# A change to a kernel

A Trainium2 kernel in raw Bass. Each change is traced through the code before it is run; then its result is given, and at the end why.

## The inputs

From the reference program:

~~~python
kernel_name = 'mk_flamingo_gated_d2_seqx_r4_5016f5'
~~~

The reference program's inputs, by name, type and shape:

~~~text
x: float32 [8, 256, 512]
ctx_2048: float32 [8, 256, 512]
g_xattn: float32 [2]
g_ffn: float32 [2]
L0_xattn_Wh: float32 [4, 128, 128]
L0_xattn_wg_w: float32 [512, 512]
L0_xattn_wo_w: float32 [512, 512]
L0_xattn_gn_gamma: float32 [512]
L0_xattn_gn_beta: float32 [512]
L0_ffn_W_up: float32 [512, 512]
L0_ffn_W_down: float32 [512, 512]
L0_ffn_W_gate: float32 [8, 512]
L0_ffn_W_expert: float32 [512, 512]
L1_ffn_w_gate: float32 [512, 64]
L1_ffn_w_shared_up: float32 [512, 256]
L1_ffn_w_shared_down: float32 [128, 512]
L1_ffn_w_up: float32 [64, 512, 128]
L1_ffn_w_down: float32 [64, 64, 512]
~~~

## The kernel

This version passes the check below. Parts that the changes do not touch are left out, as marked.

~~~python
from contextlib import ExitStack
import numpy as np
import concourse.bass as bass
from concourse import mybir
F32 = mybir.dt.float32
BF16 = mybir.dt.bfloat16
U32 = mybir.dt.uint32
ALU = mybir.AluOpType
ACT = mybir.ActivationFunctionType
AX = mybir.AxisListType
P = 128
NB, S, D = 8, 256, 512
T = S // P
NT = NB * T
KC = D // P
# ... lines 16 to 24 left out
SH = 128
# ... lines 26 to 42 left out
def build(nc, io, out):
# ... lines 44 to 50 left out
    with ExitStack() as outer:
        def sem(name):
            return outer.enter_context(nc.semaphore(name))
        def sb(name, shape, dt=F32, ctx=outer):
            return ctx.enter_context(nc.sbuf_tensor(name, shape, dt))
# ... lines 56 to 66 left out
        with ExitStack() as mid:
# ... lines 68 to 73 left out
            wsu = sb("wsu", [P, KC, 2 * SH], ctx=mid)
# ... lines 75 to 90 left out
            banks = mid.enter_context(nc.psum_tensor("banks", [P, 2 * KC, D], F32))
# ... lines 92 to 134 left out
def setup_and_scores(nc, io, outer, mid, v):
# ... lines 136 to 139 left out
    sb = lambda n, s, d=F32: mid.enter_context(nc.sbuf_tensor(n, s, d))
    put, banks = v["put"], v["banks"]
    mask = put("mask", [P, T, H0, S], 0)
    cT = [put(f"a_cT{u}", [P, KC, S], 8 + 4 * u) for u in range(2)]
# ... lines 144 to 152 left out
    gates = sb("gates", [P, 4])
# ... lines 154 to 171 left out
    v.update(a_done=at_done, a_stored=stored, a_q_mm=q_mm, a_tanh=tg_done, a_consts=consts_ok, a_const=pool_c, a_v_ok=v_ok)
    def sync(sp):
# ... lines 174 to 180 left out
        def load_ctx(b, u):
            sp.dma_start(cT[u][:, :, :], io["ctxT"][bass.ds(b, 1), :, :].rearrange("o p (k s) -> (o p) k s", k=KC)).then_inc(cT_in[u], 16)
# ... lines 183 to 192 left out
        sp.dma_start(gates[:, :], io["gates"]).then_inc(gates_in, 16)
# ... lines 194 to 233 left out
    def scalar(act):
        act.preload_act_table(ACT.Exp)
        act.wait_ge(gram_mm, 1)
        nc.scalar.activation(gram[:, :, :], pX[:, 0:H0 * P].rearrange("p (h e) -> p h e", h=H0), ACT.Copy).then_inc(gram_ok, 1)
        A = nc.scalar.activation
        def turned(i, u, c):
# ... lines 240 to 242 left out
            A(xnT[u][:, :, :], pX[:, :].rearrange("p (k s) -> p k s", k=KC), ACT.Copy).then_inc(xT_ok, 1)
        def valued(i, u):
            act.wait_ge(v_mm, at(i, u))
            A(val[u][:, :, :], pY[:, :].rearrange("p (t d) -> p t d", t=T), ACT.Copy).then_inc(v_ok, 1)
        def queried(i, u):
            act.wait_ge(q_mm, at(i, u))
            A(qT[:, :, :], pX[:, :].rearrange("p (k s) -> p k s", k=KC), ACT.Copy).then_inc(q_ok, 1)
        turned(0, 0, 0)
        act.wait_ge(gates_in, 16)
        A(tg_x[:, :], gates[:, 0:2], ACT.Tanh).then_inc(tg_done, 1)
        A(tg_f[:, :], gates[:, 2:4], ACT.Tanh).then_inc(tg_done, 1)
# ... lines 254 to 263 left out
    def vector(dve):
# ... lines 265 to 300 left out
        for j, part in enumerate(computed):
            dve.wait_ge(sc_chain, 2 + j)
            nc.vector.scalar_tensor_tensor(out=part(mask), in0=part(AT), scalar=-1.0, in1=part(AT), op0=ALU.mult, op1=ALU.max).then_inc(at_done, 1)
        for j, part in enumerate(computed):
            dve.wait_ge(at_done, 1 + j)
            nc.vector.tensor_scalar(part(AT), part(mask), 1.0, None, ALU.max).then_inc(at_done, 1)
        dve.wait_ge(at_done, 4)
    def tensor(pe):
        mm = nc.tensor.matmul
# ... lines 310 to 312 left out
        for h in range(H0):
            last = mm(pX[:, h * P:(h + 1) * P], whT[:, h, :], whT[:, h, :], start=True, stop=True)
        last.then_inc(gram_mm, 1)
        pe.wait_ge(zero_set, 1)
        for k in range(3):
            mm(pS[k][:, :], zeros[:, 0:P], zeros[:, :], start=True, stop=False, skip_group_check=True)
# ... lines 319 to 326 left out
        def values(i, u):
# ... lines 328 to 331 left out
            for t in range(T):
                for h in range(H0):
                    last = mm(pY[:, t * D + h * P:t * D + (h + 1) * P], cT[u][:, h, t * P:(t + 1) * P], wh[:, h, :], start=True, stop=True)
            last.then_inc(v_mm, 1)
        def queries(i, u):
            pe.wait_ge(xT_ok, at(i, u))
            for h in range(H0):
                last = mm(pX[:, h * S:(h + 1) * S], gram[:, h, :], xnT[u][:, h, :], start=True, stop=True)
            last.then_inc(q_mm, 1)
        def scores(i, u):
            for h in range(H0):
                mm(pS[h // 2][:, (h % 2) * S:(h % 2 + 1) * S], cT[u][:, h, 0:P], qT[:, h, :], start=False, stop=False, skip_group_check=True)
                last = mm(pS[2][:, h * P:(h + 1) * P], cT[u][:, h, P:S], qT[:, h, P:S], start=False, stop=False, skip_group_check=True)
# ... lines 345 to 363 left out
        for k in range(3):
            last = mm(pS[k][:, :], zeros[:, 0:P], zeros[:, :], start=False, stop=True, skip_group_check=True)
# ... lines 366 to 368 left out
F.out0+0 T.S0+1 T.sum1a+2 T.sum1b+2 F.stats+0 T.V4+2 F.norm+0 T.V5+2 T.V6+2 T.Q7+2 F.out1+0 T.S1+1 T.sum1c+2 F.gateA+0 T.add0+2 F.turnA+0 F.turnB+0
R.x0+3 T.S2+1 T.V7+2 T.Z1+2 T.A1+2 R.acc+2 T.add1+2 T.cT+1 F.next+0 F.gateB+0 T.S3+1 T.P0+1 R.stats+2 F.x1a+0 R.keep+2 T.S4+1 T.M0+1 F.x1b+0 T.Q0+1
R.turnA+2 R.norm+2 F.stats2+0 R.turnB+2 F.norm2+0 T.Q1+1 T.V0+1 F.turn2A+0 F.turn2B+0 R.gates+2 T.S5+1 R.top+2 F.best+0 F.mix+0 R.x1+3 T.S6+1 F.upA+0
T.S7+1 F.upB+0 T.Q2+1 F.weight+0 T.P1+1 F.expert0+0 F.expert1+0 R.slots+2 T.sum0a+1 R.x2+3 T.M1+1 R.weigh+2 T.Q3+1 F.down0+0 F.keys+0 R.pos+2 R.x3+3
T.Q4+1 F.down1+0 T.Q5+1 T.sum0b+1 T.sum0c+1 T.V1+1 T.V2+1 F.stats3+0 T.Z0+1 T.V3+1 F.norm3+0 T.A0+1 T.Q6+1
""".split()]
STEPS = 7
ENDING = [(u.split("/")[0], int(u.split("/")[1])) for u in """
F.out0/7 R.x0/4 T.S0/6 F.out1/7 T.sum1a/5 F.stats/7 T.add0/5 T.S1/6 F.norm/7 F.gateA/7 T.Q7/5 T.cT/6 T.sum1b/5 F.turnA/7 T.V4/5 T.sum1c/5 T.V5/5
T.S2/6 F.turnB/7 F.gateB/7 T.S3/6 T.P0/6 T.Z1/5 T.V6/5 R.x1/4 T.V7/5 T.S4/6 T.add1/5 T.A1/5 T.M0/6 R.stats/5 F.x1a/7 T.Q0/6 F.x1b/7 T.Q1/6 R.norm/5
# ... lines 379 to 389 stand in the diff
LB = NB - 1
LATE = (3, 4, 5, 6)
UPS = tuple(c for c in range(NB) if c not in LATE)
RELEASES = {
    "F.out0": ("n_ok", 2, 1), "F.out1": ("n_ok", 2, 2), "F.turnA": ("yT_ok", 2, 1), "F.turnB": ("yT_ok", 2, 2),
    "F.gateA": ("zT_ok", 2, 1), "F.gateB": ("zT_ok", 2, 2), "F.x1a": ("x1_ok", 2, 1), "F.x1b": ("x1_ok", 2, 2),
    "F.turn2A": ("x2T_ok", 2, 1), "F.turn2B": ("x2T_ok", 2, 2), "F.mix": ("mix_ok", 2, 2),
    "F.upA": ("uT_ok", 2, 1), "F.upB": ("uT_ok", 2, 2), "F.expert0": ("e_ok", 2, 1), "F.expert1": ("e_ok", 2, 2),
    "F.down0": ("x2_ok", 2, 1), "F.down1": ("x2_ok", 2, 2),
    "T.M0": ("mrow_ok", 2, 1), "T.M1": ("mrow_ok", 2, 2), "T.Z0": ("sums_ok", 2, 1), "T.Z1": ("sums_ok", 2, 2),
    "R.turnA": ("x4T_ok", 2, 1), "R.turnB": ("x4T_ok", 2, 2), "R.gates": ("mark_ok", 1, 1), "R.pos": ("route_ok", 1, 1),
    "L.M1": ("mrow_ok", 2, 2), "L.Z0": ("sums_ok", 2, 1), "L.V4": ("sums_ok", 2, 2),
# ... lines 402 to 411 stand in the diff
    units[units.index(("F.gateA", 0))] = ("G.gateA", 0)
    units[units.index(("F.gateB", 0))] = ("G.gateB", 0)
    units.insert(units.index(("F.out1", 0)) + 1, ("G.second", 0))
    early = {("F.x1b", 0): (("G.out0", 1), ("G.out1", 1)), ("F.weight", 0): (("F.stats", 1), ("F.norm", 1)),
             ("F.norm3", 0): (("F.turnA", 1), ("F.turnB", 1), ("F.gateA", 1))}
    moved = [(f"F.{n}", 1) for n in ("out0", "out1", "stats", "norm", "turnA", "turnB", "gateA")]
    units = [u for unit in units if unit not in moved for u in (unit, *early.get(unit, ()))]
    return [("G.first", 0)] + units + ENDING
SCHEDULE = schedule()
def occupants():
    placed, holder, last, kept, lent = {}, [None] * (NW + 1), -1, None, False
    free = lambda old, c: (RELEASES[old][0], RELEASES[old][1] * c + RELEASES[old][2])
    for name, b in SCHEDULE:
# ... lines 425 to 427 left out
        elif name == "L.S7b":
            holder[0:2] = [(name, b)] * 2
            last, lent = NW - 1, False
        elif name in RELEASES:
            if (name, b) in CHOSEN:
                slot = CHOSEN[name, b]
# ... lines 434 to 441 left out
            if name == "L.V4":
                kept = (name, b)
        elif name in ("T.A1", "L.A1"):
            kept = None
    return placed
def quad_holders():
    held, lent, waits = ("n_ok", 4), None, {}
    for name, b in SCHEDULE:
        if name in PIECES:
            i, _, _, halved = PIECES[name]
            waits[name, b] = lent if halved else held
            if halved:
                lent = ("mx_ok", 8 * b + i + 1)
            else:
                held = ("mx_ok", 8 * b + i + 1)
# ... lines 457 to 474 left out
def main_loop(nc, io, outer, mid, v):
    sem = lambda n: outer.enter_context(nc.semaphore(n))
    sb = lambda n, s, d=F32: mid.enter_context(nc.sbuf_tensor(n, s, d))
    ident, ident16, ones32, ones16, before16 = (v[n] for n in "ident ident16 ones32 ones16 before16".split())
    mhalf, iota_e, place_e, tg_x, tg_f, AT = (v[n] for n in "mhalf iota_e place_e tg_x tg_f AT".split())
    wg, wo, wupT, wdnT, wmix, wg1, wsu, wsd = (v[n] for n in "wg wo wupT wdnT wmix wg1 wsu wsd".split())
# ... lines 481 to 483 left out
    put, banks, at_done, stored, consts_ok = (v[n] for n in "put banks a_done a_stored a_consts".split())
# ... lines 485 to 489 left out
    acc = [put(f"r_acc{u}", [P, T, D], 64 + 4 * u) for u in range(2)]
# ... lines 491 to 494 left out
    norm = put("f_norm", [P, T, D], 93)
# ... lines 496 to 498 left out
    cT = put("b_cT", [P, KC, S], 109)
    rsum = put("t_rsum", [P, D], 113)[:, :]
    nrT = [put(f"r_nrT{b}", [P, KC, S], 81 + 4 * b) for b in range(len(UPS) - 1)]
# ... lines 502 to 518 left out
    raw = [t[:, 0:2, :].rearrange("p k s -> p (k s)") for t in nrT + [normRT]]
    stR, mvR, vepsR, rstdR = sb("r_st", [P, T, 6]), sb("r_mv", [P, T, 2]), sb("r_veps", [P, T]), sb("r_rstd", [P, T])
    top = sb("r_top", [P, T, 8])
# ... lines 522 to 536 left out
    def bank(name, b):
        return work[WORK[name, b][0]]
# ... lines 539 to 541 left out
    W = {}
# ... lines 543 to 553 left out
        W[name] = sem("b_" + name)
# ... lines 555 to 569 left out
    def sync(sp):
# ... lines 571 to 573 left out
        def t_values(b):
            since(sp, W["pv_mm"], 8 * b)
            sp.dma_start(cT[:, :, :], io["ctxT"][b, :, :].rearrange("p (k s) -> p k s", k=KC)).then_inc(W["cT_in"], 16)
# ... lines 577 to 597 left out
        def r_acc(b):
            sp.wait_ge(W["x3_ok"], 2 * b + 2)
            sp.dma_start(acc_d[b * T:(b + 1) * T, :, :].rearrange("t p d -> p t d"), acc[b % 2][:, :, :]).then_inc(W[f"accst{b % 2}"], 16)
# ... lines 601 to 603 left out
        def shared_rows(b):
            sp.wait_ge(W["x1_ok"], 2 * NB)
            sp.wait_ge(W["nr_kept"], 16 * (UPS[-2] + 1))
            for k, c in enumerate(UPS[:-1]):
                sp.dma_start(nrT[k][:, :, :], nrT_d[c, :, :].rearrange("p (k s) -> p k s", k=KC)).then_inc(W["nr_in"], 16)
# ... lines 609 to 613 left out
    def gpsimd(pool):
# ... lines 615 to 624 left out
            def stage(b):
                pool.wait_ge(W["f_var"], nth_norm(b, k))
                g_.tensor_tensor(rstdF[:, :], vepsF[:, :], mhalf[:, :], ALU.pow).then_inc(W["f_rstd_ok"], 1)
# ... lines 628 to 632 left out
            def stage(b):
                pool.wait_ge(W["r_var"], last(b, t))
                g_.tensor_tensor(rstdR[:, t:t + 1], vepsR[:, t:t + 1], mhalf[:, t:t + 1], ALU.pow).then_inc(W["r_rstd_ok"], 1)
# ... lines 636 to 655 left out
        def add(g):
            def stage(b):
                pool.wait_ge(W["att_ok"], 2 * b + g + 1)
                since(pool, W[f"accst{b % 2}"], 16 * (b // 2))
                g_.tensor_tensor(acc[b % 2][:, g, :], xs[b % 2][:, g, :], att[:, :], ALU.add).then_inc(W["x3_ok"], 1)
# ... lines 661 to 666 left out
            def stage(b):
                if n == 0:
                    pool.wait_ge(W["route_ok"], b + 1)
                    if b == 0:
                        pool.wait_ge(W["xs_zero"], 16 * PAIRS)
                per = T * TOPK // 4
                for j in range(n * per, (n + 1) * per):
                    send_row(b, j // TOPK, j % TOPK)
            return stage
        def last_rows(t, first, end):
            def stage(b):
                pool.wait_ge(W["route_ok"], last(b, t))
                for k in range(first, end):
                    send_row(b, t, k)
            return stage
        steps({"R.stats": r_rsqrt, "F.stats": f_rsqrt(1), "F.stats2": f_rsqrt(2), "F.stats3": f_rsqrt(3),
               "T.add0": add(0), "T.add1": add(1), "T.sum0a": sum_up(0, 1), "T.sum0b": sum_up(0, 2), "T.sum0c": sum_up(0, 3),
               "L.sum0a": sum_up(0, 1), "L.sum0b": sum_up(0, 2), "L.sum0c": sum_up(0, 3),
               "T.sum1a": sum_up(1, 1), "T.sum1b": sum_up(1, 2), "T.sum1c": sum_up(1, 3),
               "R.x0": send_rows(0), "R.x1": send_rows(1), "R.x2": send_rows(2), "R.x3": send_rows(3),
               "L.stats0": last_rsqrt(0), "L.stats1": last_rsqrt(1),
               "L.rows0a": last_rows(0, 0, 4), "L.rows0b": last_rows(0, 4, TOPK), "L.rows1": last_rows(1, 0, TOPK)})
    def scalar(act):
        A = nc.scalar.activation
        act.wait_ge(consts_ok, 5)
        def f_affine(half):
            def stage(b):
                if b == 0:
                    act.wait_ge(v["gate_in"], 16 * 3)
                act.wait_ge(W["nT_mm"], 2 * b + half + 1)
                p = halves(bank(f"F.turn{'AB'[half]}", b))
                for j in range(2):
                    k = 2 * half + j
                    done = A(hT[:, k, :], p[:, j, :], ACT.Identity, bias=beta[:, k:k + 1], scale=gamma[:, k:k + 1])
                done.then_inc(W["yT_ok"], 1)
            return stage
        def f_turn2(half):
            def stage(b):
                act.wait_ge(W["x2T_mm"], 2 * b + half + 1)
                A(normT[:, 2 * half:2 * half + 2, :], halves(bank(f"F.turn2{'AB'[half]}", b)), ACT.Copy).then_inc(W["x2T_ok"], 1)
            return stage
        def f_best(b):
            act.wait_ge(W["gap_ok"], b + 1)
            p = halves(bank("F.mix", b))
            for t in range(T):
                done = A(p[:, t, 0:1], m8[:, t, 0:1], ACT.Exp, bias=m8[:, t, 1:2], scale=-1.0)
            done.then_inc(W["egap_ok"], 1)
        def f_up(half):
            def stage(b):
                act.wait_ge(W["up_mm"], 2 * b + half + 1)
                A(hT[:, 2 * half:2 * half + 2, :], halves(bank(f"F.up{'AB'[half]}", b)), ACT.Relu).then_inc(W["uT_ok"], 1)
            return stage
        def rows_of(g):
            def stage(b):
                act.wait_ge(W["mT_mm"], 2 * b + g + 1)
                A(mrow[g][:, :], bank(f"{'TL'[b == LB]}.M{g}", b)[:, :].bitcast(BF16)[:, 0:D], ACT.Copy).then_inc(W["mrow_ok"], 1)
            return stage
        def exps(s):
            g, n = s // KC, s % KC
            def stage(b):
                e = 8 * b + s
                since(act, W["pv_mm"], e - NP + 1)
                before = 2 * b + g - 1
                since(act, W["sum_ok"], 3 * before + (1, 1, 2, 3)[n])
                act.wait_ge(W["st_mm"], e + 1)
                A(probs[s % NP][:, :, :], quad[:, :, :], ACT.Exp, scale=SCALE1).then_inc(W["exp_ok"], 1)
            return stage
        def last_exps(n):
            def stage(b):
                act.wait_ge(W["pv_mm"], 8 * b - NP + n + 1)
                if n >= KC:
                    act.wait_ge(W["sum_ok"], 3 * nth_sum(b, 0) + (1, 1, 2, 3)[n - KC])
                act.wait_ge(W["st_mm"], 8 * b + n + 1)
                A(probs[n % NP][:, :, :], quad[:, :, :], ACT.Exp, scale=SCALE1).then_inc(W["exp_ok"], 1)
            return stage
        def keep(g):
            def stage(b):
                act.wait_ge(W["pv_mm"], 8 * b + 4 * g + 4)
                since(act, W["x3_ok"], 2 * b + g)
                A(att[:, :], pV[:, :], ACT.Copy).then_inc(W["kept_ok"], 1)
            return stage
        def r_turn(half):
            def stage(b):
                act.wait_ge(W["x4T_mm"], 2 * b + half + 1)
                since(act, W["nr_kept"], 16 * b)
                A(normRT[:, 2 * half:2 * half + 2, :], halves(bank(f"R.turn{'AB'[half]}", b)), ACT.Copy).then_inc(W["x4T_ok"], 1)
            return stage
        def r_exps(part):
            def stage(b):
                each, ts, n = tiles(b, part)
                act.wait_ge(W["top_ok"], n)
                A(etop[:, ts, :], top[:, ts, :], ACT.Exp, scale=-1.0).then_inc(W["etop_ok"], 1)
                act.wait_ge(W["etop_ok"], 2 * n - 1)
                A(etop[:, ts, :], etop[:, ts, :], ACT.Identity, bias=ones32[:, 0:1]).then_inc(W["etop_ok"], 1)
            return stage
        def last_turn(t):
            def stage(b):
                act.wait_ge(W["x4T_mm"], 2 * b + t + 1)
                act.wait_ge(W["nr_kept"], 16 * b)
                A(normRT[:, :, t * P:(t + 1) * P], bank(f"L.turn{t}", b)[:, :].rearrange("p (k s) -> p k s", k=KC), ACT.Copy).then_inc(W["x4T_ok"], 1)
# ... lines 767 to 772 left out
        def clearing(stage, when):
            def both(b):
                stage(b)
                if when(b) and fills:
                    clear(*fills.pop(0))
            return both
        stages = {"F.turnA": f_affine(0), "F.turnB": f_affine(1), "F.turn2A": f_turn2(0), "F.turn2B": f_turn2(1), "F.best": f_best,
                  "F.upA": f_up(0), "F.upB": f_up(1), "T.M0": rows_of(0), "T.M1": rows_of(1), "T.V3": keep(0), "T.V7": keep(1),
                  "R.turnA": r_turn(0), "R.turnB": r_turn(1), "R.pos": r_exps(None),
                  "L.M0": rows_of(0), "L.M1": rows_of(1), "L.V3": keep(0), "L.K1": keep(1),
                  "L.V7": lambda b: keep(1)(b) if b == LB else None}
        for t in range(T):
            stages[f"L.turn{t}"] = last_turn(t)
            stages[f"L.pos{t}"] = r_exps(t)
        for s in range(NG * KC):
            stages[f"T.Q{s}"] = exps(s)
            stages[f"L.Q{s}"] = last_exps(s)
        for name in ("F.turnA", "F.turnB", "F.turn2A", "F.turn2B", "F.best", "F.upA", "F.upB"):
            stages[name] = clearing(stages[name], lambda b: b > 0)
        for name in ["T.M0", "T.M1"] + [f"T.Q{s}" for s in range(NG * KC)]:
            stages[name] = clearing(stages[name], lambda b: b < 2)
# ... lines 794 to 803 stand in the diff
        V = nc.vector
        done = {"f": 0, "t": 0, "r": 0}
        dve.wait_ge(v["a_tanh"], 2)
        dve.wait_ge(consts_ok, 5)
        def link(stream, ins):
            s = W[stream + "_chain"]
            done[stream] += 1
            ins.then_inc(s, 1)
            dve.wait_ge(s, done[stream])
        def moments(stream, st, mv, veps, ok):
# ... lines 814 to 823 left out
        def f_norm(b):
# ... lines 825 to 827 left out
            for t in range(T):
                V.tensor_scalar(norm[:, t, :], out_bank(t, b)[:, :], mvF[:, t, 0:1], rstdF[:, t:t + 1],
                                ALU.subtract, ALU.mult).then_inc(W["n_ok"], 1)
        def f_gate(half):
            def stage(b):
                dve.wait_ge(W["yT_ok"], 2 * b + half + 1)
                dve.wait_ge(W["gate_mm"], 2 * b + half + 1)
                V.scalar_tensor_tensor(out=zT[:, 2 * half:2 * half + 2, :], in0=halves(quad[:, G - 1 - half, :] if b == 0 else bank(f"F.gate{'AB'[half]}", b)), scalar=0.0,
                                       in1=hT[:, 2 * half:2 * half + 2, :], op0=ALU.max, op1=ALU.mult).then_inc(W["zT_ok"], 1)
            return stage
        def f_res1(t):
            def stage(b):
                dve.wait_ge(W["x1_mm"], 2 * b + t + 1)
                if t == 0:
                    dve.wait_ge(W["x_in"], 16 * (b + 1))
                V.scalar_tensor_tensor(out=xs[b % 2][:, t, :], in0=bank(f"F.x1{'ab'[t]}", b)[:, :], scalar=tg_x[:, 0:1],
                                       in1=xin[:, t, :], op0=ALU.mult, op1=ALU.add).then_inc(W["x1_ok"], 1)
# ... lines 845 to 851 left out
        def f_norm2(b):
            dve.wait_ge(W["f_rstd_ok"], nth_norm(b, 2))
            for t in range(T):
                V.tensor_scalar(norm[:, t, :], xs[b % 2][:, t, :], mvF[:, t, 0:1], rstdF[:, t:t + 1],
                                ALU.subtract, ALU.mult).then_inc(W["x2n_ok"], 1)
        def f_best(b):
            dve.wait_ge(W["lg_mm"], b + 1)
            p = halves(bank("F.mix", b))
# ... lines 860 to 862 left out
        def f_weight(b):
            dve.wait_ge(W["egap_ok"], b + 1)
            x, p = xs[b % 2], halves(bank("F.mix", b))
# ... lines 866 to 871 left out
        def f_expert(t):
            def stage(b):
                x = xs[b % 2]
                dve.wait_ge(W["ex_mm"], 2 * b + t + 1)
                V.scalar_tensor_tensor(out=x[:, t, MIX:D], in0=bank(f"F.expert{t}", b)[:, 0:D - MIX], scalar=rw[:, t:t + 1],
                                       in1=x[:, t, MIX:D], op0=ALU.mult, op1=ALU.add).then_inc(W["e_ok"], 1)
            return stage
        def f_down(t):
            def stage(b):
                x = xs[b % 2]
                dve.wait_ge(W["dn_mm"], 2 * b + t + 1)
                dve.wait_ge(W["mix_ok"], 2 * b + t + 1)
                dve.wait_ge(W["e_ok"], 2 * b + t + 1)
                V.scalar_tensor_tensor(out=x[:, t, :], in0=bank(f"F.down{t}", b)[:, :], scalar=tg_f[:, 0:1], in1=x[:, t, :],
                                       op0=ALU.mult, op1=ALU.add).then_inc(W["x2_ok"], 1)
# ... lines 887 to 898 left out
        def maxima(n):
            g, m = n // KC, n % KC
            def stage(b):
                dve.wait_ge(W["s_mm"], 8 * b + n + 1)
                if m == 0:
                    since(dve, W["nmp_ok"], 2 * b + g - 1)
                V.tensor_reduce(nmx[g][:, m, :], quad[:, :, :], axis=AX.X, op=ALU.max, negate=True).then_inc(W["mx_ok"], 1)
            return stage
        def last_maxima(name):
            i, n, qs, halved = PIECES[name]
            g, m = n // KC, n % KC
            def stage(b):
                dve.wait_ge(W["s_mm"], 8 * b + i + 1)
                V.tensor_reduce(nmx[g][:, m, qs], (pair_b if halved else quad)[:, :, :], axis=AX.X, op=ALU.max, negate=True).then_inc(W["mx_ok"], 1)
            return stage
        def parts(g):
            def stage(b):
                dve.wait_ge(W["mx_ok"], 8 * b + (KC * (g + 1) if b < LB else (5, 13)[g]))
                dve.wait_ge(W["zero_ok"], 1)
                since(dve, W["mT_mm"], 2 * b + g)
                link("t", V.tensor_copy(nmp[:, :, :, 0], nmx[g][:, :, :]))
                link("t", V.tensor_tensor(nmr[:, 0, :, :], nmx[g][:, :, :], nmp[:, :, :, 0], ALU.subtract))
                link("t", V.tensor_copy(nmp[:, :, :, 1], nmr[:, 0, :, :]))
                link("t", V.tensor_tensor(nmr[:, 1, :, :], nmr[:, 0, :, :], nmp[:, :, :, 1], ALU.subtract))
                V.tensor_copy(nmp[:, :, :, 2], nmr[:, 1, :, :]).then_inc(W["nmp_ok"], 1)
            return stage
        def attended(g):
            def stage(b):
# ... lines 927 to 930 left out
                z = bank(f"{'TL'[b == LB]}.Z{g}" if by_pool(b, g) else f"L.V{KC * g}", b)
# ... lines 932 to 941 left out
        def last_add(g):
            def stage(b):
                dve.wait_ge(W["att_ok"], 2 * b + g + 1)
                dve.wait_ge(W[f"accst{b % 2}"], 16 * (b // 2))
                V.tensor_tensor(acc[b % 2][:, g, :], xs[b % 2][:, g, :], att[:, :], ALU.add).then_inc(W["x3_ok"], 1)
# ... lines 947 to 954 left out
            def stage(b):
                dve.wait_ge(W["x3_ok"], 2 * b + t + 1)
                link("r", V.bn_stats(stR[:, t, :], acc[b % 2][:, t, :]))
                link("r", V.bn_aggr(mvR[:, t, :], stR[:, t, :]))
                V.tensor_scalar(vepsR[:, t:t + 1], mvR[:, t, 1:2], LN_EPS, None, ALU.add).then_inc(W["r_var"], 1)
# ... lines 960 to 963 left out
            def stage(b):
                dve.wait_ge(W["r_rstd_ok"], last(b, t))
                if t == 0:
                    dve.wait_ge(W[f"xscat{b % 2}"], 16 * T * TOPK * (b // 2))
                    dve.wait_ge(W["x4T_mm"], 2 * b)
                V.tensor_scalar(normR[b % 2][:, t, 0:D], acc[b % 2][:, t, :], mvR[:, t, 0:1], rstdR[:, t:t + 1],
                                ALU.subtract, ALU.mult).then_inc(W["x4n_ok"], 1)
                if t == 0:
                    next_tokens(b)
# ... lines 973 to 982 left out
        def r_top(part):
            def stage(b):
# ... lines 985 to 988 left out
                gates = lambda t: bank("R.gates", b) if part is None else bank(f"L.gates{t}", b)
# ... lines 990 to 1038 left out
            def stage(b):
                each, ts, n = tiles(b, part)
                dve.wait_ge(W["etop_ok"], 2 * n)
                link("r", V.reciprocal(sig[:, ts, :], etop[:, ts, :]))
                link("r", V.tensor_reduce(wsum[:, 0, ts], sig[:, ts, 0:TOPK], axis=AX.X, op=ALU.add))
                link("r", V.reciprocal(wsum[:, 1, ts], wsum[:, 0, ts]))
                for t in each:
                    V.tensor_scalar(comb_all[:, b * T + t, :], sig[:, t, 0:TOPK], wsum[:, 1, t:t + 1], tg_f[:, 1:2], ALU.mult, ALU.mult)
            return stage
        stages = {"G.gateA": f_gate(0), "G.gateB": f_gate(1), "F.stats": f_stats, "F.norm": f_norm, "F.stats2": f_stats2, "F.norm2": f_norm2, "F.best": f_best, "F.weight": f_weight,
                  "F.stats3": f_stats3, "F.norm3": f_norm3, "T.P0": parts(0), "T.P1": parts(1), "T.A0": attended(0), "T.A1": attended(1),
                  "R.stats": r_stats, "R.norm": r_norm, "R.top": r_top(None), "R.slots": r_slots(None), "R.weigh": r_weigh(None),
                  "L.P0": parts(0), "L.P1": parts(1), "L.A0": attended(0), "L.A1": attended(1)}
        for t in range(T):
# ... lines 1053 to 1057 left out
            stages[f"L.stats{t}"] = last_stats(t)
            stages[f"L.norm{t}"] = last_norm(t)
            stages[f"L.top{t}"] = r_top(t)
            stages[f"L.slots{t}"] = r_slots(t)
            stages[f"L.weigh{t}"] = r_weigh(t)
        for n in range(KC * NG):
            stages[f"T.S{n}"] = maxima(n)
        for name in PIECES:
            stages[name] = last_maxima(name)
        steps(stages)
    def tensor(pe):
        mm, tr = nc.tensor.matmul, nc.tensor.transpose
        def open_bank(name, b):
            k, before = WORK[name, b]
            if before:
                pe.wait_ge(W[before[0]], before[1])
            return work[k]
# ... lines 1075 to 1085 left out
        def by_rows(dst, lhs, w, t, ready=None, first=0):
            for k in range(KC):
                if ready and k % 2 == 0:
                    pe.wait_ge(ready, first + k // 2)
                ins = mm(dst, lhs[:, k, t * P:(t + 1) * P], w[:, k, :], start=(k == 0), stop=(k == KC - 1))
            return ins
        def by_features(dst, w, rhs, half, ready=None, first=0):
            for j in range(2):
                o = 2 * half + j
                for k in range(KC):
                    if ready and j == 0 and k % 2 == 0:
                        pe.wait_ge(ready, first + k // 2)
                    ins = mm(dst[:, j * S:(j + 1) * S], w[:, k, o * P:(o + 1) * P], rhs[:, k, :], start=(k == 0), stop=(k == KC - 1))
            return ins
        def f_out(s):
            def stage(b):
# ... lines 1102 to 1107 left out
                dst = quad[:, s, :] if b == 1 else open_bank(f"F.out{s}", b)
                for h in range(H0):
                    for t in range(T):
                        ins = mm(dst[:, h * P:(h + 1) * P], AT[:, t, h, s * P:(s + 1) * P],
# ... lines 1112 to 1114 left out
        def f_turn(half):
            def stage(b):
                transposes(open_bank(f"F.turn{'AB'[half]}", b), norm, half, W["n_ok"], 2 * b + 1).then_inc(W["nT_mm"], 1)
            return stage
        def f_gate(half):
            def stage(b):
                if half == 0:
                    pe.wait_ge(W["xnT_in"], 16 * (b + 1))
                by_features(open_bank(f"F.gate{'AB'[half]}", b), wg, xnT, half).then_inc(W["gate_mm"], 1)
# ... lines 1124 to 1130 left out
        def f_x1(t):
            def stage(b):
                if b == 0:
                    pe.wait_ge(v["wo_in"], 16)
                by_rows(open_bank(f"F.x1{'ab'[t]}", b)[:, :], zT, wo, t, W["zT_ok"], 2 * b + 1).then_inc(W["x1_mm"], 1)
            return stage
        def f_turn2(half):
            def stage(b):
                transposes(open_bank(f"F.turn2{'AB'[half]}", b), norm, half, W["x2n_ok"], 2 * b + 1).then_inc(W["x2T_mm"], 1)
            return stage
        def f_mix(b):
            if b == 0:
                pe.wait_ge(v["ffn_in"], 16 * 3)
            dst = halves(open_bank("F.mix", b))
# ... lines 1145 to 1147 left out
        def f_up(half):
            def stage(b):
                if b == 0:
                    pe.wait_ge(v["ffn_in"], 16 * 3)
                by_features(open_bank(f"F.up{'AB'[half]}", b), wupT, normT, half, W["x2T_ok"], 2 * b + 1).then_inc(W["up_mm"], 1)
            return stage
        def f_expert(t):
            def stage(b):
                pe.wait_ge(W["x2T_ok"], 2 * b + 2)
                by_rows(open_bank(f"F.expert{t}", b)[:, 0:D - MIX], normT, wmix[:, :, D // 2:EX], t).then_inc(W["ex_mm"], 1)
            return stage
        def f_down(t):
            def stage(b):
                by_rows(open_bank(f"F.down{t}", b)[:, :], hT, wdnT, t, W["uT_ok"], 2 * b + 1).then_inc(W["dn_mm"], 1)
            return stage
        def scores(n):
            g, m = n // KC, n % KC
            def stage(b):
                if m == 0:
                    pe.wait_ge(W["q_ok"], 2 * b + g + 1)
                if n == 0:
                    pe.wait_ge(W[f"key_in{b % 2}"], 16 * (b // 2 + 1))
                open_quad(f"T.S{n}", b)
                for q in range(G):
                    r = slice(q * HD, (q + 1) * HD)
                    ins = mm(quad[:, q, :], qry[b % 2][r, g, m * P:(m + 1) * P], key[b % 2][r, g, :], start=True, stop=True)
                ins.then_inc(W["s_mm"], 1)
            return stage
        def last_scores(name):
            i, n, qs, halved = PIECES[name]
            g, m = n // KC, n % KC
            def stage(b):
                if n in (0, KC):
                    pe.wait_ge(W["q_ok"], 2 * b + g + 1)
                if i == 0:
# ... lines 1183 to 1188 stand in the diff
                open_quad(name, b)
                dst = pair_b if halved else quad
                for q in range(qs.start, qs.stop):
                    r = slice(q * HD, (q + 1) * HD)
                    ins = mm(dst[:, q - qs.start, :], qry[b % 2][r, g, m * P:(m + 1) * P], key[b % 2][r, g, :], start=True, stop=True)
                ins.then_inc(W["s_mm"], 1)
            return stage
        def last_weighted(s):
            g, n = s // KC, s % KC
            def stage(b):
# ... lines 1199 to 1201 left out
                z = open_bank(f"L.V{s}", b) if n == 0 else bank(f"L.V{KC * g}", b)
                for q in range(G):
                    r = (g * G + q) * HD
                    mm(pV[q * HD:(q + 1) * HD, :], cT[:, n, r:r + HD], probs[s % NP][:, q, :], start=(n == 0), stop=(n == KC - 1))
                for q in range(G):
                    ins = mm(z[q * HD:(q + 1) * HD, :], ones32[:, :], probs[s % NP][:, q, :], start=(n == 0), stop=(n == KC - 1))
                ins.then_inc(W["pv_mm"], 1)
            return stage
        def rows_of(g):
            def stage(b):
                pe.wait_ge(W["nmp_ok"], 2 * b + g + 1)
                dst = open_bank(f"{'TL'[b == LB]}.M{g}", b)[:, :].bitcast(BF16)
                for m in range(KC):
                    ins = tr(dst[:, m * P:(m + 1) * P], nmp[:, m, :, :].rearrange("p h k -> p (h k)"), ident16[:, :])
                ins.then_inc(W["mT_mm"], 1)
            return stage
        def shifted(s):
            g, n = s // KC, s % KC
            def stage(b):
                if n == 0:
                    pe.wait_ge(W["mrow_ok"], 2 * b + g + 1)
                open_quad(f"{'TL'[b == LB]}.Q{s}", b)
                for q in range(G):
                    r = slice(q * HD, (q + 1) * HD)
                    mm(quad[:, q, :], key[b % 2][r, g, n * P:(n + 1) * P], qry[b % 2][r, g, :], start=True, stop=False)
                for q in range(G):
                    r = slice(q * HD, q * HD + 3)
                    ins = mm(quad[:, q, :], ones16[r, :], mrow[g][r, :], start=False, stop=True)
                ins.then_inc(W["st_mm"], 1)
            return stage
        def weighted(s):
            g, n = s // KC, s % KC
            def stage(b):
                pe.wait_ge(W["exp_ok"], 8 * b + s + 1)
                if s == 0:
                    pe.wait_ge(W["cT_in"], 16 * (b + 1))
                if n == 0:
                    since(pe, W["kept_ok"], 2 * b + g)
                for q in range(G):
                    r = (g * G + q) * HD
                    ins = mm(pV[q * HD:(q + 1) * HD, :], cT[:, n, r:r + HD], probs[s % NP][:, q, :], start=(n == 0), stop=(n == KC - 1))
                ins.then_inc(W["pv_mm"], 1)
            return stage
        def sums(g):
            def stage(b):
                dst = open_bank(f"{'TL'[b == LB]}.Z{g}", b)
                pe.wait_ge(W["sum_ok"], 3 * nth_sum(b, g) + 3)
                for q in range(G):
                    ins = mm(dst[q * HD:(q + 1) * HD, :], ones32[:, :], psum0[:, q, :], start=True, stop=True)
                ins.then_inc(W["z_mm"], 1)
            return stage
        def r_turn(half):
            def stage(b):
                if b == 0:
                    pe.wait_ge(v["route_in"], 16 * 3)
                transposes(open_bank(f"R.turn{'AB'[half]}", b), normR[b % 2], half, W["x4n_ok"], 2 * b + 1).then_inc(W["x4T_mm"], 1)
            return stage
        def r_gates(b):
            pe.wait_ge(W["x4T_ok"], 2 * b + 2)
            dst = open_bank("R.gates", b)
# ... lines 1262 to 1264 left out
        def last_turn(t):
            def stage(b):
                pe.wait_ge(W["x4n_ok"], 2 * b + t + 1)
                dst = open_bank(f"L.turn{t}", b)
                for k in range(KC):
                    ins = tr(dst[:, k * P:(k + 1) * P], normR[b % 2][:, t, k * P:(k + 1) * P], ident[:, :])
                ins.then_inc(W["x4T_mm"], 1)
            return stage
        def last_gates(t):
            def stage(b):
                pe.wait_ge(W["x4T_ok"], 2 * b + t + 1)
                by_rows(open_bank(f"L.gates{t}", b)[:, 0:E1], normRT, wg1, t).then_inc(W["gt_mm"], 1)
            return stage
        def last_pos(t):
            def stage(b):
                pe.wait_ge(W["m_ok"], last(b, t))
                dst = open_bank(f"L.pos{t}", b)
                mm(dst[:, 0:E1], before16[:, :], chosen16[:, t, :], start=True, stop=False)
                if t == 1:
                    mm(dst[:, 0:E1], ones16[:, :], chosen16[:, 0, :], start=False, stop=False)
                mm(dst[:, 0:E1], ones16[:, :], cum16[b % 2][:, :], start=False, stop=True).then_inc(W["pos_mm"], 1)
# ... lines 1286 to 1296 stand in the diff
            dst = open_bank("R.pos", b)
            for t in range(T):
                mm(dst[:, t * E1:(t + 1) * E1], before16[:, :], chosen16[:, t, :], start=True, stop=False)
                if t == 1:
                    mm(dst[:, t * E1:(t + 1) * E1], ones16[:, :], chosen16[:, 0, :], start=False, stop=False)
                ins = mm(dst[:, t * E1:(t + 1) * E1], ones16[:, :], cum16[b % 2][:, :], start=False, stop=True)
            ins.then_inc(W["pos_mm"], 1)
        stages = {"G.first": first_gate, "G.second": second_gate, "F.mix": f_mix, "T.M0": rows_of(0), "T.M1": rows_of(1), "T.Z0": sums(0), "T.Z1": sums(1),
                  "R.gates": r_gates, "R.pos": r_pos, "L.M0": rows_of(0), "L.M1": rows_of(1)}
        for t in range(T):
            c = "AB"[t]
            stages[f"F.out{t}"] = stages[f"G.out{t}"] = f_out(t)
            stages[f"F.turn{c}"] = f_turn(t)
            stages[f"F.gate{c}"] = f_gate(t)
            stages[f"F.x1{'ab'[t]}"] = f_x1(t)
            stages[f"F.turn2{c}"] = f_turn2(t)
            stages[f"F.up{c}"] = f_up(t)
            stages[f"F.expert{t}"] = f_expert(t)
            stages[f"F.down{t}"] = f_down(t)
            stages[f"R.turn{c}"] = r_turn(t)
            stages[f"L.turn{t}"] = last_turn(t)
# ... lines 1318 to 1324 stand in the diff
            stages[f"T.S{n}"] = scores(n)
            stages[f"T.Q{n}"] = stages[f"L.Q{n}"] = shifted(n)
            stages[f"T.V{n}"] = weighted(n)
        for name in PIECES:
            stages[name] = last_scores(name)
        steps(stages)
    v.update(W=W, quad=quad, work=work, pV=pV, xg=xg, eo=eo, xT=xT, e_acc=e_acc, diag=diag, shT=shT, raw=raw)
    return dict(sync=sync, gpsimd=gpsimd, scalar=scalar, vector=vector, tensor=tensor)
def ring_turns(banks, tiles, halves):
    fills = []
# ... lines 1335 to 1343 left out
    before = {f: (copied(*fills[i - banks]), halves * fills[i - banks][1] + fills[i - banks][2] + 1)
              for i, f in enumerate(fills) if i >= banks}
# ... lines 1346 to 1350 left out
def experts(nc, io, out, outer, mid, v):
# ... lines 1352 to 1355 left out
    sb = lambda n, s, d=F32: mid.enter_context(nc.sbuf_tensor(n, s, d))
    ident, comb_all = v["ident"], v["comb_all"]
    xs_d, y_d, acc_d, w_in = v["xs_d"], v["y_d"], v["acc_d"], v["w_in"]
    wu, wd, both = pair_weights(v)
# ... lines 1360 to 1364 left out
    W, xg, eo, xT, acc, diag, shT, wsd, raw, tg_f = (v[n] for n in "W xg eo xT e_acc diag shT wsd raw tg_f".split())
    xT = xT + [v["AT"]]
    lateT = [xT[(PAIRS - 3 + n // 2) % 3][:, n % 2, :, :] for n in range(len(LATE))]
    wsu, nrT_d = v["wsu"], v["nrT_d"]
# ... lines 1369 to 1372 left out
    slot_of, before = ring_turns(len(ring), HC, HT)
# ... lines 1374 to 1385 left out
    def sync(sp):
# ... lines 1387 to 1395 left out
        def load_acc():
            sp.wait_ge(W["shT_ok"], len(UPS))
# ... lines 1398 to 1400 left out
            sp.dma_start(acc[:, acc_slot(first):acc_slot(NT - 1) + 1, :], acc_d[first:NT, :, :].rearrange("i p d -> p i d")).then_inc(W["acc_in"], 16)
# ... lines 1402 to 1442 left out
    def scalar(act):
        A = nc.scalar.activation
        def turned(p, e):
            act.wait_ge(T_mm, HC * p + HT * e + 1)
            since(act, up_mm[e], p - 2)
            A(xT[p % 3][:, e, :, 0:P], ring[slot_of["turn", p, e, 0]][:, :].rearrange("p (k s) -> p k s", k=KC), ACT.Copy).then_inc(xA_ok, 1)
        def gated(p, e):
            act.wait_ge(up_mm[e], p + 1)
            since(act, h_ok, 2 * p - 1 + e)
            A(gate[e * HE:(e + 1) * HE, :], pU[e][(1 - e) * HE:(2 - e) * HE, 0:CAP], ACT.Silu).then_inc(gate_ok[e], 1)
        def evicted(p, t):
# ... lines 1454 to 1456 left out
            A(eo[p % OB][:, t, :], ring[slot_of["down", p, t, 0]][:, :], ACT.Copy).then_inc(oA_ok, 1)
# ... lines 1458 to 1460 left out
        def shared_silu(b):
            act.wait_ge(W["raw_ok"], b + 1)
            A(shT[:, UPS[b], :], raw[b][:, S:2 * S], ACT.Silu).then_inc(W["es_ok"], 1)
# ... lines 1464 to 1484 left out
        def late_silu(n):
            act.wait_ge(late_mm, n + 1)
            A(shT[:, LATE[n], :], pU[n % 2][:, S:2 * S], ACT.Silu).then_inc(late_act, 1)
# ... lines 1488 to 1490 left out
        for i in range(NT):
# ... lines 1492 to 1494 left out
            act.dma_start(out.rearrange("b (t p) d -> (b t) p d", p=P)[i, :, :], acc[:, acc_slot(i), :]).then_inc(out_st, 16)
        act.wait_ge(out_st, 16 * NT)
    def vector(dve):
# ... lines 1498 to 1555 left out
        for i in range(NT):
# ... lines 1557 to 1570 left out
            V.tensor_tensor(acc[:, acc_slot(i), :], acc[:, acc_slot(i), :], pD[i % HC][:, :], ALU.add).then_inc(part_ok, 1)
    def tensor(pe):
        mm, tr = nc.tensor.matmul, nc.tensor.transpose
# ... lines 1574 to 1588 left out
        def up(p, e):
# ... lines 1590 to 1608 left out
        for p in range(2):
            for e in range(2):
                transpose(p, e)
                if p == 0 and e == 1:
# ... lines 1613 to 1616 left out
                    pe.wait_ge(W["raw_ok"], len(UPS))
# ... lines 1618 to 1627 left out
        def halves(i):
            j = 2 * i
            u = j % (XB + OB)
            if i == 0:
                pe.wait_ge(W["shT_ok"], len(UPS))
# ... lines 1633 to 1667 left out
def kernel(x, ctx_2048, g_xattn, g_ffn, L0_xattn_Wh, L0_xattn_wg_w, L0_xattn_wo_w, L0_xattn_gn_gamma,
# ... lines 1669 to 1675 left out
    arrays = {
# ... lines 1677 to 1679 left out
        "gates": c(np.concatenate([np.tile(a(g_xattn)[None, :], (P, 1)), np.tile(a(g_ffn)[None, :], (P, 1))], axis=1)),
# ... lines 1681 to 1702 left out
~~~

## The check

Each version is built for the chip and then run in the instruction-level simulator with its race detector on. The run must end, and the outputs must be finite and agree with the reference within bounds. A version can fail by a data race, a semaphore race, a deadlock, NaN or inf, wrong values, a read of memory that it has not written, or a refusal by the build. The simulator fills memory that was never written with NaN and refuses most reads of bytes that still belong to an earlier tile.

## Change 1, to the kernel above

~~~diff
--- before.py
+++ after.py
@@ -379,11 +379,12 @@
 F.stats2/7 T.V0/6 R.turnA/5 R.turnB/5 T.V1/6 F.norm2/7 T.S5/6 F.turn2A/7 F.turn2B/7 R.gates/5 T.S6/6 F.keys/7 F.mix/7 R.top/5 F.best/7 T.S7/6 T.P1/6
 F.upA/7 T.Q2/6 F.weight/7 F.upB/7 F.expert0/7 T.Q3/6 T.M1/6 R.x2/4 R.weigh/5 F.expert1/7 T.sum0a/6 R.pos/5 T.V2/6 T.sum0b/6 T.Q4/6 R.keep/5 L.load/7 R.slots/5
 F.down0/7 T.sum0c/6 T.Q5/6 F.down1/7 T.Q6/6 T.V3/6 T.Z0/6 T.Q7/6 F.stats3/7 R.x3/4 F.norm3/7 T.A0/6 L.V4/6 L.S0/7 L.S1a/7 T.add0/6 R.x0/5 L.V5/6 L.S2/7 L.S1b/7
-L.V6/6 R.x1/5 L.S3/7 L.V7/6 T.cT/7 L.more/7 L.P0/7 L.M0/7 L.K1/6 L.Q0/7 T.A1/6 L.S4a/7 R.x2/5 T.add1/6 L.S4b/7 L.Q1/7 L.V0/7 R.x3/5 R.stats/6 L.S5a/7
-L.sum0a/7 L.Q2/7 L.S5b/7 L.V1/7 R.norm/6 L.S6a/7 L.sum0b/7 L.Q3/7 R.turnA/6 L.S6b/7 L.V2/7 L.S7a/7 L.sum0c/7 R.turnB/6 L.V3/7 L.S7b/7 R.gates/6
-R.acc/5 R.acc/6 R.keep/6 L.P1/7 L.M1/7 R.top/6 L.Z0/7 L.Q4/7 R.pos/6 R.slots/6 R.x0/6 L.A0/7 R.weigh/6 L.add0/7 L.stats0/7 R.x1/6 L.Q5/7 L.V4/7 L.norm0/7
-R.x2/6 L.Q6/7 L.V5/7 L.turn0/7 L.Q7/7 L.gates0/7 L.top0/7 L.V6/7 R.x3/6 L.pos0/7 L.slots0/7 L.V7/7 L.up0/7 L.A1/7 L.up1/7 L.add1/7 L.stats1/7 L.rows0a/7
-L.rows0b/7 L.norm1/7 L.turn1/7 L.gates1/7 L.top1/7 L.pos1/7 L.slots1/7 L.rows1/7 L.weigh0/7 L.weigh1/7 L.up2/7 L.up3/7 F.next/7
+L.V6/6 R.x1/5 L.S3/7 L.V7/6 T.cT/7 L.more/7 L.up0a/7 L.up0b/7 L.P0/7 L.M0/7 L.K1/6 L.up0c/7 L.up0d/7 L.Q0/7 T.A1/6 L.S4a/7 R.x2/5 T.add1/6 L.up1a/7 L.up1b/7
+L.S4b/7 L.Q1/7 L.V0/7 R.x3/5 R.stats/6 L.S5a/7 L.sum0a/7 L.up1c/7 L.Q2/7 L.S5b/7 L.up1d/7 L.V1/7 L.S6a/7 R.norm/6 L.sum0b/7 L.Q3/7 L.S6b/7 L.V2/7
+R.turnA/6 L.S7a/7 L.sum0c/7 L.V3/7 R.turnB/6 L.S7b/7 R.gates/6 R.acc/5 R.acc/6 R.keep/6 L.P1/7 L.M1/7 R.top/6 L.Z0/7 L.Q4/7 R.pos/6 R.slots/6 R.x0/6
+L.A0/7 R.weigh/6 L.add0/7 L.stats0/7 R.x1/6 L.Q5/7 L.V4/7 L.norm0/7 R.x2/6 L.Q6/7 L.V5/7 L.turn0/7 L.Q7/7 L.gates0/7 L.top0/7 L.V6/7 R.x3/6 L.pos0/7
+L.slots0/7 L.V7/7 L.up2/7 L.A1/7 L.add1/7 L.stats1/7 L.rows0a/7 L.rows0b/7 L.norm1/7 L.turn1/7 L.gates1/7 L.top1/7 L.pos1/7 L.slots1/7 L.rows1/7
+L.weigh0/7 L.weigh1/7 L.up3/7 F.next/7
 """.split()]
 NW = 3
 NP = 4
@@ -402,10 +403,12 @@
     "L.turn0": ("x4T_ok", 2, 1), "L.turn1": ("x4T_ok", 2, 2), "L.gates0": ("mark_ok", 1, 1), "L.gates1": ("mark_ok", 1, 2),
     "L.pos0": ("route_ok", 1, 1), "L.pos1": ("route_ok", 1, 2), "L.M0": ("mrow_ok", 2, 1), "L.S7b": ("mx_ok", 8, 13),
 } | {f"L.up{c}": ("raw_ok", 0, c + 1) for c in range(len(UPS))}
+PARTED = (0, 1)
+RELEASES |= {f"L.up{c}a": RELEASES.pop(f"L.up{c}") for c in PARTED}
 PIECES = {name: (i, n, slice(2 * half, 2 * half + 2) if halved else slice(0, G), halved) for i, (name, n, half, halved) in enumerate((
     ("L.S0", 0, 0, False), ("L.S1a", 1, 0, True), ("L.S2", 2, 0, False), ("L.S1b", 1, 1, True), ("L.S3", 3, 0, False),
     *((f"L.S{n}{'ab'[half]}", n, half, True) for n in range(KC, 2 * KC) for half in range(2))))}
-CHOSEN = {("L.V4", 6): 2, ("L.M0", 7): 0, ("R.turnA", 6): 2, ("R.turnB", 6): 2, ("R.gates", 6): 2}
+CHOSEN = {("L.V4", 6): 2, ("L.up0a", 7): 1, ("L.M0", 7): 0, ("L.up1a", 7): 2, ("R.turnA", 6): 2, ("R.turnB", 6): 2, ("R.gates", 6): 2}
 QUADS = {f"{p}.{u}{n}": (s, n + 1) for u, s in (("S", "mx_ok"), ("Q", "exp_ok")) for n in range(8) for p in "TL" if p + u != "LS"}
 def schedule():
     units = [(name, s - lag) for s in range(STEPS) for name, lag in ORDER if 0 <= s - lag < NB]
@@ -794,10 +797,10 @@
         def shared_raw(c):
             def stage(b):
                 act.wait_ge(W["su_mm"], c + 1)
-                A(raw[c], bank(f"L.up{c}", b)[:, :], ACT.Copy).then_inc(W["raw_ok"], 1)
+                A(raw[c], bank(f"L.up{c}a" if c in PARTED else f"L.up{c}", b)[:, :], ACT.Copy).then_inc(W["raw_ok"], 1)
             return stage
         for c in range(len(UPS)):
-            stages[f"L.up{c}"] = shared_raw(c)
+            stages[f"L.up{c}d" if c in PARTED else f"L.up{c}"] = shared_raw(c)
         steps(stages)
         assert not fills
     def vector(dve):
@@ -1183,6 +1186,7 @@
                     pe.wait_ge(W[f"key_in{b % 2}"], 16 * (b // 2 + 1))
                 if name == "L.S4a":
                     pe.wait_ge(W["mrow_ok"], 2 * b + 1)
+                    pe.wait_ge(W["raw_ok"], 1)
                 if name == "L.S1a":
                     for s, count in WORK[name, b]:
                         pe.wait_ge(W[s], count)
@@ -1286,11 +1290,21 @@
             return stage
         def shared_up(c):
             def stage(b):
-                if c == 0:
-                    pe.wait_ge(W["nr_in"], 16 * (len(UPS) - 1))
                 if UPS[c] == LB:
                     pe.wait_ge(W["x4T_ok"], 2 * b + 2)
                 by_features(open_bank(f"L.up{c}", b), wsu, normRT if UPS[c] == LB else nrT[c], 0).then_inc(W["su_mm"], 1)
+            return stage
+        def shared_up_part(c, part):
+            j = part // 2
+            def stage(b):
+                if part == 0:
+                    if c == 0:
+                        pe.wait_ge(W["nr_in"], 16 * (len(UPS) - 1))
+                    open_bank(f"L.up{c}a", b)
+                for k in range(2 * (part % 2), 2 * (part % 2) + 2):
+                    ins = mm(bank(f"L.up{c}a", b)[:, j * S:(j + 1) * S], wsu[:, k, j * P:(j + 1) * P], nrT[c][:, k, :], start=(k == 0), stop=(k == KC - 1))
+                if part == 3:
+                    ins.then_inc(W["su_mm"], 1)
             return stage
         def r_pos(b):
             pe.wait_ge(W["m_ok"], b + 1)
@@ -1318,7 +1332,11 @@
             stages[f"L.gates{t}"] = last_gates(t)
             stages[f"L.pos{t}"] = last_pos(t)
         for c in range(len(UPS)):
-            stages[f"L.up{c}"] = shared_up(c)
+            if c in PARTED:
+                for part in range(4):
+                    stages[f"L.up{c}{'abcd'[part]}"] = shared_up_part(c, part)
+            else:
+                stages[f"L.up{c}"] = shared_up(c)
         stages["L.Z0"] = sums(0)
         for n in range(KC * NG):
             stages[f"L.V{n}"] = last_weighted(n) if n >= KC else weighted(n)
~~~

### Trace

1. Hunks in diff order.
 - ENDING: `L.up0` becomes `L.up0a..d/7`, placed after `L.more/7` and around `L.P0`, `L.M0`, `L.K1`. `L.up1` becomes `L.up1a..d/7`, placed around `L.S4a` to `L.V1`. `R.norm/6`, `R.turnA/6` and `L.S6a` shift slightly.
 - RELEASES: the keys `L.up0` and `L.up1` become `L.up0a` and `L.up1a`.
 - CHOSEN: `L.up0a` takes work bank 1 and `L.up1a` takes bank 2.
 - Scalar: the copy for c in (0, 1) reads `bank("L.up{c}a")` and runs at stage `L.up{c}d`.
 - `last_scores`: `L.S4a` gains a wait of `raw_ok` >= 1.
 - Tensor: `shared_up_part` issues two matmuls per part for each column half, and part 3 increments `su_mm`. The stage table registers the parts.

2. Names and counts. `RELEASES |= {... RELEASES.pop(...)}` carries over ("raw_ok", 0, 1) and ("raw_ok", 0, 2). `shared_up(c)` now serves only c = 2 and 3. `su_mm` goes 1 and 2 from the parts, then 3 and 4, so `act.wait_ge(W["su_mm"], c + 1)` still matches. Only the "a" stage is in RELEASES, so `WORK["L.up0a", 7]` exists, and both PE and ACT look it up under that name. The "b" to "d" names need no placement. This closes.

3. Arithmetic of the parts. Part 0 has j=0, k=0,1; part 1 has j=0, k=2,3; part 2 has j=1, k=0,1; part 3 has j=1, k=2,3. `start=(k == 0)` falls in parts 0 and 2, and `stop=(k == KC - 1)` in parts 1 and 3. Group j=0 has ended before j=1 starts in the same bank. So the second start clears has_written bits that no later matmul of group 0 needs; the Trainium skill's PSUM page says a start clears bits and leaves data. Columns j*256 to j*256+255 and `wsu[:, k, j*P:(j+1)*P]` equal the old `by_features` with half 0. Values are right.

4. Do `raw[0]` and `raw[1]` overwrite live data? They alias `nrT[c][:, 0:2, :]`. The copy waits for `su_mm` c+1, placed on part 3's last matmul, and matmuls complete in order. All reads of `nrT[c]` are finished. Part 0 of c=0 waits `nr_in` >= 48 for all three loads, which also covers c=1 on the same queue. Closed by `pe.wait_ge(W["nr_in"], 16 * (len(UPS) - 1))`.

5. Bank 2 for `L.up1a/7`. The earlier tenant named in CHOSEN is `L.V4/6`, released by `sums_ok` 2*6+2 = 14. That release stands before it in the DVE order, at `T.A1/6`. Its next tenant is `R.turnA/6`, released by `raw_ok` 2. On ACT, `L.up1d` stands before `R.turnA/6`, so the copy is not behind its own waiter. No cycle appears there.

6. What is in bank 1 when `L.up0a/7` arrives? `pair_b` is the halved-scores buffer. Its definition is left out. `holder[0:2] = [(name, b)] * 2` at `L.S7b` says it is work banks 0 and 1. `L.S4a` agrees: it waits `mrow_ok` for `L.M0` (bank 0) and now `raw_ok` 1 for `L.up0a` (bank 1) before writing `pair_b` again. The PIECES indices are S0=0, S1a=1, S2=2, S1b=3, S3=4. So `L.S1b/7` has PE write `pair_b`, one bank for each of its two q, and DVE reduces `pair_b` and increments `mx_ok` to 8*7+4 = 60.

7. Does PE know of `mx_ok` 60 before `L.up0a`? The PE order is `L.S1b/7`, `L.V6/6`, `L.S3/7`, `L.V7/6`, `L.up0a/7`.
 - `L.S3` is not halved, so it waits `held`, which is S2's `mx_ok` 8*7+3 = 59. That is one short of S1b.
 - `L.V6/6` and `L.V7/6` have n = 2 and 3, so they open no bank. Their printed work reads `cT` and `probs` of batch 6. Lines 1199 to 1201 are left out, but these stages consume exponentials of batch 6, issued before `L.S0/7`.
 - `nr_in` is set by the loads in `shared_rows`, whose printed waits are `x1_ok` 16 and `nr_kept`. `T.cT/6` ahead of it on that queue waits for `pv_mm`, a PE count. None depends on the DVE reduction of S1b.

8. Can `open_bank("L.up0a", 7)` supply it? It waits `WORK[...]`'s `before`, made by `free(*holder[slot])`, which looks up RELEASES. S1b has no entry in RELEASES; of the score pieces only `L.S7b` has one, and that asks for `mx_ok` 8*7+13 = 69, far later than PE could reach here. So the holder of bank 1 is a tenant that left before `L.S1a`, and its release says nothing of S1b. Lines 425 to 427 and 434 to 441 are left out, yet no RELEASES key names the needed count of 60.

9. How was this covered before the change? The first use of a lent bank after S1b was `L.M0` in bank 0, behind `pe.wait_ge(W["nmp_ok"], 2 * b + g + 1)`. `parts(0)` produces that after `mx_ok` 8*7+5 = 61, so S1b's reduction was finished. The new `L.up0a` sits before `L.M0` in PE's order and has no such wait.

10. The consequence: PE part 0 writes work bank 1 with `start=True`, while the DVE `tensor_reduce` of `pair_b` for `L.S1b/7` reads that bank on the same partitions. They are on two engines, and PE reaching the write does not imply DVE finished. The PSUM page calls same-bank access by two engines a collision. PE has V6, S3 and V7 between, so the read may well be over in time, but no semaphore says so.

11. Remaining places. `L.S4a`'s new `raw_ok` 1 is produced by ACT at `L.up0d`, before `L.Q0`; that needs `su_mm` 1, which PE issued earlier. No cycle. `L.up2` and `L.up3` keep release counts 3 and 4. Whether `wsu` has landed hangs on unprinted sync lines; the former first use of `wsu` printed only the same `nr_in` wait.

12. Weighing. The arithmetic and counts hold. The unordered pair in steps 7 to 10 is the fault met first: `L.up0a/7` on PE against `L.S1b/7` on DVE in work bank 1. It would pass only if an unprinted line orders `mx_ok` 60 before it. The forecast is a data race.

Verdict before the run: it fails with a data race (chance of passing: 21 in 100).

### Result

The version failed with a data race.

~~~text
PsumBankConflict: PSUM bank conflict (core 0): PE WRITE(banks) and the earlier DVE READ(banks) both use PSUM bank 5, partitions 0-31, and nothing orders them: the earlier instruction is DVE instruction #725 and engine PE is only synchronized with DVE instructions through #724.
Prior Instruction I-4507 : DVE TensorReduce wait:S[b_s_mm]>=60 out=[dt.float32@t_nmx0_set+6:[[16, 128], [1, 2]]] in=[dt.float32@banks_set+2048:[[4096, 128], [512, 2], [1, 512]]] op=AluOpType.max axis=AxisListType.X negate=True  update:S[b_mx_ok]++1
Current Instruction I-8385 :  PE Matmult wait:S[b_x2_ok]>=16 out=[dt.float32@banks_set+2560:[[4096, 128], [1, 256]]] in=[dt.float32@r_nrT0_89_set:[[1024, 128], [1, 256]], dt.float32@wsu_set:[[1024, 128], [1, 128]]] start_tensor_calc=True stop_tensor_calc=False tile_size=(128, 128) tile_position=(0, 0) 
~~~

## Trying a fix

Steps 7 to 10 found this fault. The DVE reduction that waits `s_mm` >= 60 is `L.S1b/7`, reading `pair_b`; PE's write in bank 5 is part 0 of `L.up0a/7`. PE needs `mx_ok` >= 60 there, since `x2_ok` >= 16 and `nr_in` do not cover that reduction.

~~~diff
--- before.py
+++ after.py
@@ -1300,4 +1300,5 @@
                 if part == 0:
                     if c == 0:
+                        pe.wait_ge(W["mx_ok"], 8 * b + PIECES["L.S1b"][0] + 1)
                         pe.wait_ge(W["nr_in"], 16 * (len(UPS) - 1))
                     open_bank(f"L.up{c}a", b)
~~~

The index of `L.S1b` is 3, so the wait asks for 8*7+3+1 = 60, the increment that the conflicting reduction makes. Its scores precede `L.up0a` on PE, and the reduction precedes `L.P0` on DVE, so no cycle appears. `L.up1a` uses bank 2, outside `pair_b`, and `L.S4a` already waits for both borrowed tenants. No space is added. The remaining risk is an unprinted wait for `wsu` or another ordering that the early move lost. Chance of passing: 86 in 100.

The patched version passed the check.

The pass confirms that a wait for `mx_ok` 60 before `open_bank` orders the pair and brings no deadlock, and no access to `wsu` was reported; the patched version was not run on a chip. It cures the fault with exactly the needed count. PE's later work now queues behind that reduction, so that overlap is given up. Moving `L.up0a` and `L.up0b`, in that order, behind `L.M0` in `ENDING` is another possible mend, not run; `L.up0a` alone would leave part 1 ahead of the part that opens the bank.

## Why change 1 failed

A TensorE write and a VectorE read of one PSUM bank and quadrant need a semaphore between them. The PSUM page of the Trainium skill lists such an overlap as a hardware error, so a chip is exposed whenever the two meet. Before the change `L.M0` came first on the lent banks, behind `nmp_ok` 15, which `parts(0)` raises only after `mx_ok` 61.

The trace in hindsight. Steps 7 and 8 decided it and hold: a wait one short of the needed count, and a bank release belonging to an older tenant. Step 9 named what protected the old order.

Step 6 inferred from `holder[0:2]` that `pair_b` is work banks 0 and 1; the message's offsets agree. Step 8 argued past left-out lines of `occupants`, and the message's wait on `x2_ok`, which the `RELEASES` entry of `F.down1` would give for batch 7, bears it out. Step 7 left open lines 1199 to 1201; the message, with PE synchronized only through the instruction before the reduction, shows that no wait there covers it.

Step 11's doubt about `wsu` having landed is settled for the simulator only: the patched version passed with that access unchanged.

To carry over. When a stage that borrows a PSUM bank is moved earlier in a queue, recount whether a wait on that engine covers the bank's latest reader; a release table that names only an older tenant does not.
